# GRU kernel: per-slot DMA semaphores for x loads and output stores merged, and the GpSimd/Vector handshake for the output path recounted

A Trainium2 kernel in raw Bass, reviewed for correctness before it was run.

## The reference

~~~python
import numpy as np
import jax
import jax.numpy as jnp
def _softmax(x, axis=-1):
    return jax.nn.softmax(x, axis=axis)
def _gelu(x):
    return jax.nn.gelu(x, approximate=True)
def _silu(x):
    return jax.nn.silu(x)
def _sigmoid(x):
    return jax.nn.sigmoid(x)
def _layernorm(x, axis=-1, eps=1e-05):
    m = jnp.mean(x, axis=axis, keepdims=True)
    v = jnp.var(x, axis=axis, keepdims=True)
    return (x - m) / jnp.sqrt(v + eps)
def _scatter_add(tgt, idx, src, axis=0):
    return tgt.at[idx].add(src)
def _segment_sum(src, seg, n):
    return jax.ops.segment_sum(src, seg, n)
kernel_name = 'mk_cond_resid_d1_seqx_r2_fb1bed'
def setup_inputs(seed: int=0):
    np.random.seed(seed)
    _w = jnp.asarray
    def _rec_inputs():
        import jax
        import jax.numpy as jnp
        _rk = jax.random.key(seed)
        x = -0.000125 + 0.9999 * jax.random.normal(jax.random.fold_in(_rk, 1), (64, 128, 512), jnp.float32)
        _lenS = 128 - jax.random.randint(jax.random.fold_in(_rk, 7), (64,), 0, max(1, 128 // 4) + 1, jnp.int32)
        _lenS2 = 128 - jax.random.randint(jax.random.fold_in(_rk, 8), (64,), 0, max(1, 128 // 4) + 1, jnp.int32)
        cond_1024 = -0.00493535 + 1.00056 * jax.random.normal(jax.random.fold_in(_rk, 11), (64, 512), jnp.float32)
        return (x, cond_1024)
    x, cond_1024 = _rec_inputs()
    def _L0_cond_setup():
        import jax, jax.numpy as jnp
        import numpy as np
        INPUT_DIM = 512
        HIDDEN_DIM = 512
        CHUNK_SIZE = 4
        def _linear_params(key, fan_in, fan_out):
            kw, kb = jax.random.split(key)
            bound = 1.0 / np.sqrt(fan_in)
            W = jax.random.uniform(kw, (fan_in, fan_out), jnp.float32, -bound, bound)
            b = jax.random.uniform(kb, (fan_out,), jnp.float32, -bound, bound)
            return (W, b)
        def _gru_forward(x, h0, Wz, bz, Wr, br, Wh, bh, Wp, bp):
            B, T, D = x.shape
            t = jnp.arange(T)
            do_prop = ((t + 1) % CHUNK_SIZE == 0) & (t < T - 1)
            xs = jnp.transpose(x, (1, 0, 2))
            def step(h, inp):
                x_t, prop = inp
                comb = jnp.concatenate([x_t, h], axis=-1)
                z = jax.nn.sigmoid(comb @ Wz + bz)
                r = jax.nn.sigmoid(comb @ Wr + br)
                comb2 = jnp.concatenate([x_t, r * h], axis=-1)
                h_cand = jnp.tanh(comb2 @ Wh + bh)
                h_new = (1.0 - z) * h + z * h_cand
                h_next = jnp.where(prop, jnp.tanh(h_new @ Wp + bp), h_new)
                return (h_next, h_new)
            _, ys = jax.lax.scan(step, h0, (xs, do_prop))
            return jnp.transpose(ys, (1, 0, 2))
        key = jax.random.key(seed)
        ks = jax.random.split(key, 6)
        x = jax.random.normal(ks[0], (64, 256, INPUT_DIM), jnp.float32)
        h0 = jax.random.normal(ks[1], (64, HIDDEN_DIM), jnp.float32)
        Wz, bz = _linear_params(ks[2], INPUT_DIM + HIDDEN_DIM, HIDDEN_DIM)
        Wr, br = _linear_params(ks[3], INPUT_DIM + HIDDEN_DIM, HIDDEN_DIM)
        Wh, bh = _linear_params(ks[4], INPUT_DIM + HIDDEN_DIM, HIDDEN_DIM)
        Wp, bp = _linear_params(ks[5], HIDDEN_DIM, HIDDEN_DIM)
        return {'x': x, 'h0': h0, 'Wz': Wz, 'bz': bz, 'Wr': Wr, 'br': br, 'Wh': Wh, 'bh': bh, 'Wp': Wp, 'bp': bp}
    _L0_cond_all = _L0_cond_setup()
    _L0_cond_in = {k: v for k, v in _L0_cond_all.items() if k in ('Wz', 'bz', 'Wr', 'br', 'Wh', 'bh', 'Wp', 'bp')}
    del _L0_cond_all
    return {'x': x, 'cond_1024': cond_1024, 'L0_cond_Wz': _L0_cond_in['Wz'], 'L0_cond_bz': _L0_cond_in['bz'], 'L0_cond_Wr': _L0_cond_in['Wr'], 'L0_cond_br': _L0_cond_in['br'], 'L0_cond_Wh': _L0_cond_in['Wh'], 'L0_cond_bh': _L0_cond_in['bh'], 'L0_cond_Wp': _L0_cond_in['Wp'], 'L0_cond_bp': _L0_cond_in['bp']}
def reference(x, cond_1024, L0_cond_Wz, L0_cond_bz, L0_cond_Wr, L0_cond_br, L0_cond_Wh, L0_cond_bh, L0_cond_Wp, L0_cond_bp):
    import jax
    import jax.numpy as jnp
    def _L0_cond_ref(x, h0, Wz, bz, Wr, br, Wh, bh, Wp, bp):
        import jax, jax.numpy as jnp
        import numpy as np
        INPUT_DIM = 512
        HIDDEN_DIM = 512
        CHUNK_SIZE = 4
        def _linear_params(key, fan_in, fan_out):
            kw, kb = jax.random.split(key)
            bound = 1.0 / np.sqrt(fan_in)
            W = jax.random.uniform(kw, (fan_in, fan_out), jnp.float32, -bound, bound)
            b = jax.random.uniform(kb, (fan_out,), jnp.float32, -bound, bound)
            return (W, b)
        def _gru_forward(x, h0, Wz, bz, Wr, br, Wh, bh, Wp, bp):
            B, T, D = x.shape
            t = jnp.arange(T)
            do_prop = ((t + 1) % CHUNK_SIZE == 0) & (t < T - 1)
            xs = jnp.transpose(x, (1, 0, 2))
            def step(h, inp):
                x_t, prop = inp
                comb = jnp.concatenate([x_t, h], axis=-1)
                z = jax.nn.sigmoid(comb @ Wz + bz)
                r = jax.nn.sigmoid(comb @ Wr + br)
                comb2 = jnp.concatenate([x_t, r * h], axis=-1)
                h_cand = jnp.tanh(comb2 @ Wh + bh)
                h_new = (1.0 - z) * h + z * h_cand
                h_next = jnp.where(prop, jnp.tanh(h_new @ Wp + bp), h_new)
                return (h_next, h_new)
            _, ys = jax.lax.scan(step, h0, (xs, do_prop))
            return jnp.transpose(ys, (1, 0, 2))
        return _gru_forward(x, h0, Wz, bz, Wr, br, Wh, bh, Wp, bp)
    x = x + _L0_cond_ref(x, cond_1024, L0_cond_Wz, L0_cond_bz, L0_cond_Wr, L0_cond_br, L0_cond_Wh, L0_cond_bh, L0_cond_Wp, L0_cond_bp)
    return x
_drawn_inputs = setup_inputs
def setup_inputs(seed=0):
    import zlib
    import numpy as np
    out = dict(_drawn_inputs(seed))
    spreads = {}
    factors = {'L0_cond_bz': 28.431,
     'L0_cond_Wr': 23.515,
     'L0_cond_br': 64.0,
     'L0_cond_bh': 4.394,
     'L0_cond_bp': 7.723}
    for name, (base, spread) in spreads.items():
        noise = np.random.default_rng([zlib.crc32(name.encode()), seed]).standard_normal(out[name].shape)
        drawn = base * np.exp(spread * noise) if base else spread * noise
        out[name] = jnp.asarray(drawn.astype(out[name].dtype))
    for name, factor in factors.items():
        out[name] = (out[name] * factor).astype(out[name].dtype)
    return out
~~~

## The kernel before

This version passed the check below.

~~~python
from contextlib import ExitStack
import concourse.bass as bass
from concourse import mybir
ALU = mybir.AluOpType
ACT = mybir.ActivationFunctionType
F32 = mybir.dt.float32
F32R = mybir.dt.float32r
F16 = mybir.dt.float16
U32 = mybir.dt.uint32
AX_X = mybir.AxisListType.X
ABS_MAX = bass.bass_isa.ReduceOp.absmax
P = 128
CHUNK = 4
RING = 3
X_BANKS = 4
R, Z, C, PROP = range(4)
GATES = 3
EXP_MASK = 0x7F800000
TOP = 14
TINY = 2.0**-80
FILL = [(8, 22, 0), (8, 22, 0), (8, 22, 0), (6, 24, 24)]
def gru_kernel(nc, x, h0, wz, wr, wh, wp, biases, out):
    BLOCKS, _, KC, _, B = x.shape
    H = wp.shape[0]
    D = wr.shape[0] - H
    assert D == H == KC * P
    N = CHUNK * B
    GROUPS = GATES * KC
    PER_GROUP = 3 * KC
    assert sum(map(sum, FILL)) == GROUPS * PER_GROUP
    LOOPS = (BLOCKS - 2) // RING
    PEELED = BLOCKS - LOOPS * RING
    assert PEELED == 2
    rows = "(k p) n -> p k n"
    w_in = {R: wr[0:D, :].rearrange(rows, p=P), Z: wz[0:D, :].rearrange(rows, p=P), C: wh[0:D, :].rearrange(rows, p=P)}
    w_rec = {R: wr[D:, :].rearrange(rows, p=P), Z: wz[D:, :].rearrange(rows, p=P),
             C: wh[D:, :].rearrange(rows, p=P), PROP: wp.rearrange(rows, p=P)}
    with ExitStack() as ctx:
        def sb(name, shape, dt=F32):
            return ctx.enter_context(nc.sbuf_tensor(name, shape, dt))
        def sem(name):
            return ctx.enter_context(nc.semaphore(name))
        win_hi = [sb(f"win_hi{g}", [P, KC, H], F32R) for g in range(GATES)]
        win_lo = [sb(f"win_lo{g}", [P, KC, H], F32R) for g in range(GATES)]
        wrec_hi = [sb(f"wrec_hi{g}", [P, KC, H], F16) for g in range(4)]
        wrec_lo = [sb(f"wrec_lo{g}", [P, KC, H], F16) for g in range(4)]
        bias = sb("bias", [P, 4, KC])
        prop_bias = sb("prop_bias", [P, KC, B])
        x_blk = [sb(f"x_blk{n}", [P, KC, CHUNK, B]) for n in range(RING)]
        x_hi = [sb(f"x_hi{n}", [P, KC, N], F32R) for n in range(RING)]
        x_lo = [sb(f"x_lo{n}", [P, KC, N], F32R) for n in range(RING)]
        x_part = [sb(f"x_part{n}", [P, GATES, KC, CHUNK, B]) for n in range(RING)]
        stage = [sb("stage0", [P, KC, H])[:]] + [
            x_part[n][:, 0:2].rearrange("p g j s b -> p (g j s b)").rearrange("p (k n) -> p k n", k=KC) for n in (1, 2)]
        out_blk = [sb(f"out_blk{n}", [P, KC, CHUNK, B]) for n in range(RING)]
        h_even_odd = [sb("h_even", [P, KC, B]), sb("h_odd", [P, KC, B])]
        h_prop = sb("h_prop", [P, KC, B])
        h_split = sb("h_split", [P, KC, 2, B], F16)
        q_split = sb("q_split", [P, KC, 2, B], F16)
        p_split = sb("p_split", [P, KC, 2, B], F16)
        part = [sb(f"part{g}", [P, KC, B]) for g in range(4)]
        gate = [sb(f"gate{g}", [P, KC, B]) for g in range(4)]
        q_full = sb("q_full", [P, KC, B])
        keep = sb("keep", [P, KC, B])
        new = sb("new", [P, KC, B])
        unscaled = sb("unscaled", [P, KC, B])
        ones = new
        h_unscale_row = sb("h_unscale_row", [P, KC, B])
        HS = 4
        mag = sb("mag", [P, 5])
        mag_all = sb("mag_all", [P, 5])
        pow2 = sb("pow2", [P, 5])
        inv_pow2 = sb("inv_pow2", [P, 5])
        scale = sb("scale", [P, 5])
        unscale = sb("unscale", [P, 5])
        h_scale, h_unscale = scale[:, HS:HS + 1], unscale[:, HS:HS + 1]
        acc = [ctx.enter_context(nc.psum_tensor(f"acc{g}", [P, KC, 2, B], F32)) for g in range(4)]
        x_acc = [ctx.enter_context(nc.psum_tensor(f"x_acc{n}", [P, 2, N], F32)) for n in range(X_BANKS)]
        h0_loaded, bias_loaded = sem("h0_loaded"), sem("bias_loaded")
        w_loaded = [sem(f"w_loaded{n}") for n in range(3)]
        x_loaded = [sem(f"x_loaded{n}") for n in range(RING)]
        out_stored = [sem(f"out_stored{n}") for n in range(RING)]
        mag_ready, mag_reduced = sem("mag_ready"), sem("mag_reduced")
        scale_step, scale_ready, unscale_ready = sem("scale_step"), sem("scale_ready"), sem("unscale_ready")
        win_hi_ready, win_lo_ready = sem("win_hi_ready"), sem("win_lo_ready")
        wrec_hi_ready, wrec_lo_ready = sem("wrec_hi_ready"), sem("wrec_lo_ready")
        ones_ready, rows_ready = sem("ones_ready"), sem("rows_ready")
        x_hi_ready, x_lo_ready = sem("x_hi_ready"), sem("x_lo_ready")
        x_group_summed, x_group_out = sem("x_group_summed"), sem("x_group_out")
        product_done = [sem(f"product_done{g}") for g in range(4)]
        part_ready = [sem(f"part_ready{g}") for g in range(4)]
        gate_summed = [sem(f"gate_summed{g}") for g in range(4)]
        gate_ready = [sem(f"gate_ready{g}") for g in range(4)]
        q_hi_ready, q_full_ready, q_lo_ready = sem("q_hi_ready"), sem("q_full_ready"), sem("q_lo_ready")
        keep_ready, new_ready = sem("keep_ready"), sem("new_ready")
        h_new_ready, h_prop_ready = sem("h_new_ready"), sem("h_prop_ready")
        h_hi_ready, h_lo_ready = sem("h_hi_ready"), sem("h_lo_ready")
        p_hi_ready, p_lo_ready = sem("p_hi_ready"), sem("p_lo_ready")
        out_unscaled, out_ready = sem("out_unscaled"), sem("out_ready")
        WEIGHTS = [(0, R), (0, Z), (0, C), (1, R), (1, Z), (1, C), (1, PROP)]
        def slot(off):
            return off % RING
        def turn(i, off):
            return i + off // RING + 1
        block = ctx.enter_context(nc.Block())
        @block.sync
        def _(sp):
            def load_weight(n):
                rec, g = WEIGHTS[n]
                if n >= 3:
                    was = n - 3
                    if WEIGHTS[was][0]:
                        sp.wait_ge(wrec_hi_ready, was - 2)
                        sp.wait_ge(wrec_lo_ready, was - 2)
                    else:
                        sp.wait_ge(win_hi_ready, was + 1)
                        sp.wait_ge(win_lo_ready, was + 1)
                sp.dma_start(stage[n % 3], (w_rec if rec else w_in)[g]).then_inc(w_loaded[n % 3], 16)
            def load_x(m, n):
                sp.dma_start(x_blk[n][:], x[bass.ds(m, 1)].rearrange("m p k s b -> (m p) k s b")).then_inc(x_loaded[n], 16)
            load_x(0, 0)
            load_weight(0)
            load_weight(1)
            sp.dma_start(h_prop[:], h0).then_inc(h0_loaded, 16)
            sp.dma_start(bias[:], biases).then_inc(bias_loaded, 16)
            load_weight(2)
            load_x(1, 1)
            for n in range(3, 6):
                load_weight(n)
            load_x(2, 2)
            load_weight(6)
            def store_out(m, i, u):
                sp.wait_ge(out_ready, CHUNK * m + CHUNK)
                sp.dma_start(out[bass.ds(m, 1)].rearrange("m p k s b -> (m p) k s b"), out_blk[u][:]).then_inc(out_stored[u], 16)
            with sp.Fori(0, (BLOCKS - RING) // RING) as i:
                for u in range(RING):
                    store_out(RING * i + u, i, u)
                    load_x(RING * i + u + RING, u)
            for m in range((BLOCKS - RING) // RING * RING, BLOCKS):
                store_out(m, m // RING, m % RING)
                if m + RING < BLOCKS:
                    load_x(m + RING, m % RING)
            for n in range(RING):
                sp.wait_ge(out_stored[n], 16 * len(range(n, BLOCKS, RING)))
        @block.gpsimd
        def _(pool):
            for n, col in enumerate([HS, R, Z, C, PROP]):
                pool.wait_ge(mag_ready, n + 1)
                nc.gpsimd.partition_all_reduce(mag_all[:, col:col + 1], mag[:, col:col + 1], P, ABS_MAX).then_inc(mag_reduced, 1)
            def add_x(i, off):
                u, m = slot(off), RING * i + off
                for s in range(CHUNK):
                    t = CHUNK * m + s
                    pool.wait_ge(h_new_ready, t + 1)
                    nc.gpsimd.tensor_tensor(unscaled[:], h_even_odd[s % 2][:], h_unscale_row[:], ALU.mult).then_inc(out_unscaled, 1)
                    if s == 0:
                        pool.wait_ge(out_stored[u], 16 * (turn(i, off) - 1))
                    pool.wait_ge(out_unscaled, t + 1)
                    nc.gpsimd.tensor_tensor(out_blk[u][:, :, s, :], unscaled[:], x_blk[u][:, :, s, :], ALU.add).then_inc(out_ready, 1)
            pool.wait_ge(rows_ready, KC + 1)
            with pool.Fori(0, LOOPS) as i:
                for u in range(RING):
                    add_x(i, u)
            for u in range(PEELED):
                add_x(LOOPS, u)
        @block.scalar
        def _(act):
            def split_x(i, off, q):
                u = slot(off)
                if q == 0:
                    act.wait_ge(x_loaded[u], 16 * turn(i, off))
                nc.scalar.copy(x_hi[u][:, q, :], x_blk[u][:, q, :, :].rearrange("p s b -> p (s b)")).then_inc(x_hi_ready, 1)
            def copy_group(i, off, n):
                m, u = RING * i + off, slot(off)
                act.wait_ge(x_group_summed, GROUPS * m + n + 1)
                g, j = divmod(n, KC)
                nc.scalar.activation(x_part[u][:, g, j, :, :].rearrange("p s b -> p (s b)"), x_acc[n % X_BANKS][:, 0, :],
                                     ACT.Identity, bias=bias[:, g, j:j + 1]).then_inc(x_group_out, 1)
            for q in range(KC):
                split_x(0, 0, q)
            for n, (rec, g) in enumerate(WEIGHTS[:GATES]):
                act.wait_ge(w_loaded[n % 3], 16)
                nc.scalar.copy(win_hi[g][:], stage[n % 3]).then_inc(win_hi_ready, 1)
            act.wait_ge(bias_loaded, 16)
            def split_rec(n):
                g = WEIGHTS[n][1]
                act.wait_ge(w_loaded[n % 3], 16 * (n // 3 + 1))
                act.wait_ge(scale_ready, n - GATES + 2)
                nc.scalar.activation(wrec_hi[g][:], stage[n % 3], ACT.Copy, scale=scale[:, g:g + 1]).then_inc(wrec_hi_ready, 1)
            for n in range(4):
                copy_group(0, 0, n)
            for q in range(KC):
                split_x(0, 1, q)
            split_rec(3)
            for n in range(4, 8):
                copy_group(0, 0, n)
            split_rec(4)
            for n in range(8, 12):
                copy_group(0, 0, n)
            split_rec(5)
            split_rec(6)
            def squash(g, func, count):
                act.wait_ge(gate_summed[g], count)
                nc.scalar.activation(gate[g][:], gate[g][:], func).then_inc(gate_ready[g], 1)
            def steps(i, off, x_next=True, x_split=True):
                m = RING * i + off
                done = issued = 0
                for s in range(CHUNK):
                    t = CHUNK * m + s
                    gaps = FILL[s]
                    def copy_finished(gap):
                        nonlocal done, issued
                        issued += gaps[gap]
                        while x_next and done < issued // PER_GROUP:
                            copy_group(i, off + 1, done)
                            done += 1
                    squash(R, ACT.Sigmoid, t + 1)
                    copy_finished(0)
                    squash(Z, ACT.Sigmoid, t + 1)
                    squash(C, ACT.Tanh, t + 1)
                    if x_split:
                        split_x(i, off + 2, s)
                    copy_finished(1)
                    if s == CHUNK - 1 and x_next:
                        squash(PROP, ACT.Tanh, m + 1)
                        copy_finished(2)
            with act.Fori(0, LOOPS) as i:
                for u in range(RING):
                    steps(i, u)
            steps(LOOPS, 0, x_split=False)
            steps(LOOPS, 1, x_next=False, x_split=False)
        @block.vector
        def _(dve):
            def flat(ap):
                return ap.rearrange("p k b -> p (k b)")
            def split_x(off, n, q):
                u = slot(off)
                dve.wait_ge(x_hi_ready, n + 1)
                nc.vector.tensor_tensor(x_lo[u][:, q, :], x_blk[u][:, q, :, :].rearrange("p s b -> p (s b)"),
                                        x_hi[u][:, q, :].bitcast(F32), ALU.subtract).then_inc(x_lo_ready, 1)
            steps_done = [0]
            def small(ins):
                steps_done[0] += 1
                ins.then_inc(scale_step, 1)
                dve.wait_ge(scale_step, steps_done[0])
            def magnitude(col, src, least):
                small(nc.vector.tensor_reduce(mag[:, col:col + 1], src, AX_X, ALU.max, apply_absolute_value=True))
                nc.vector.tensor_scalar(mag[:, col:col + 1], mag[:, col:col + 1], least, None, ALU.max).then_inc(mag_ready, 1)
            def make_scale(col, n):
                one = slice(col, col + 1)
                dve.wait_ge(mag_reduced, n)
                small(nc.vector.tensor_scalar(pow2[:, one].bitcast(U32), mag_all[:, one].bitcast(U32), EXP_MASK, None,
                                              ALU.bitwise_and))
                small(nc.vector.tensor_scalar(inv_pow2[:, one].bitcast(U32), pow2[:, one].bitcast(U32), EXP_MASK, None,
                                              ALU.bitwise_xor))
                nc.vector.tensor_scalar(scale[:, one], inv_pow2[:, one], 2.0 ** (TOP - 1), None, ALU.mult).then_inc(scale_ready, 1)
                if col == HS:
                    nc.vector.tensor_scalar(unscale[:, one], pow2[:, one], 2.0**-TOP, None, ALU.mult).then_inc(unscale_ready, 1)
                    dve.wait_ge(unscale_ready, 1)
                else:
                    nc.vector.tensor_scalar(unscale[:, one], pow2[:, one], h_unscale, 2.0**-TOP, ALU.mult,
                                            ALU.mult).then_inc(unscale_ready, 1)
            for q in range(KC):
                split_x(0, q, q)
            for n in range(GATES):
                g = WEIGHTS[n][1]
                dve.wait_ge(win_hi_ready, n + 1)
                nc.vector.tensor_tensor(win_lo[g][:], stage[n % 3], win_hi[g][:].bitcast(F32), ALU.subtract).then_inc(win_lo_ready, 1)
                if n == 1:
                    dve.wait_ge(h0_loaded, 16)
                    magnitude(HS, flat(h_prop[:]), 1.0)
            make_scale(HS, 1)
            dve.wait_ge(scale_ready, 1)
            nc.vector.tensor_scalar(h_prop[:], h_prop[:], h_scale, None, ALU.mult).then_inc(h_prop_ready, 1)
            dve.wait_ge(h_prop_ready, 1)
            nc.vector.tensor_copy(h_split[:, :, 0, :], h_prop[:]).then_inc(h_hi_ready, 1)
            dve.wait_ge(h_hi_ready, 1)
            nc.vector.tensor_tensor(h_split[:, :, 1, :], h_prop[:], h_split[:, :, 0, :], ALU.subtract).then_inc(h_lo_ready, 1)
            def split_rec(n):
                g = WEIGHTS[n][1]
                dve.wait_ge(wrec_hi_ready, n - GATES + 1)
                nc.vector.scalar_tensor_tensor(out=wrec_lo[g][:].rearrange("p k n -> p (k n)"),
                                               in0=stage[n % 3].rearrange("p k n -> p (k n)"), scalar=scale[:, g:g + 1],
                                               in1=wrec_hi[g][:].rearrange("p k n -> p (k n)"), op0=ALU.mult,
                                               op1=ALU.subtract).then_inc(wrec_lo_ready, 1)
            def rec_scale(n):
                g = WEIGHTS[n][1]
                dve.wait_ge(w_loaded[n % 3], 16 * (n // 3 + 1))
                magnitude(g, stage[n % 3].rearrange("p k n -> p (k n)"), TINY)
                make_scale(g, n - GATES + 2)
            rec_scale(3)
            split_rec(3)
            for q in range(KC):
                split_x(1, KC + q, q)
            for n in range(4, 7):
                rec_scale(n)
                split_rec(n)
            dve.wait_ge(bias_loaded, 16)
            nc.vector.memset(ones[:], 1.0).then_inc(ones_ready, 1)
            dve.wait_ge(ones_ready, 1)
            for j in range(KC):
                nc.vector.tensor_scalar(prop_bias[:, j, :], ones[:, j, :], bias[:, PROP, j:j + 1], None, ALU.mult).then_inc(rows_ready, 1)
            nc.vector.tensor_scalar(h_unscale_row[:], ones[:], h_unscale, None, ALU.mult).then_inc(rows_ready, 1)
            dve.wait_ge(rows_ready, KC + 1)
            def sum_gate(g, count, added):
                dve.wait_ge(product_done[g], count)
                nc.vector.scalar_tensor_tensor(out=part[g][:], in0=acc[g][:, :, 0, :], scalar=unscale[:, g:g + 1], in1=added,
                                               op0=ALU.mult, op1=ALU.add).then_inc(part_ready[g], 1)
                dve.wait_ge(part_ready[g], count)
                nc.vector.scalar_tensor_tensor(out=gate[g][:], in0=acc[g][:, :, 1, :], scalar=unscale[:, g:g + 1], in1=part[g][:],
                                               op0=ALU.mult, op1=ALU.add).then_inc(gate_summed[g], 1)
            def steps(i, off, last=False, x_split=True):
                m, u = RING * i + off, slot(off)
                for s in range(CHUNK):
                    t = CHUNK * m + s
                    prop = s == CHUNK - 1 and not last
                    h_in = h_prop if s == 0 else h_even_odd[(s - 1) % 2]
                    h_out = h_even_odd[s % 2]
                    if s == 0:
                        dve.wait_ge(x_group_out, GROUPS * (m + 1))
                    sum_gate(R, t + 1, x_part[u][:, R, :, s, :])
                    dve.wait_ge(gate_ready[R], t + 1)
                    nc.vector.tensor_tensor(q_split[:, :, 0, :], gate[R][:], h_in[:], ALU.mult).then_inc(q_hi_ready, 1)
                    nc.vector.tensor_tensor(q_full[:], gate[R][:], h_in[:], ALU.mult).then_inc(q_full_ready, 1)
                    dve.wait_ge(q_hi_ready, t + 1)
                    dve.wait_ge(q_full_ready, t + 1)
                    nc.vector.tensor_tensor(q_split[:, :, 1, :], q_full[:], q_split[:, :, 0, :], ALU.subtract).then_inc(q_lo_ready, 1)
                    sum_gate(Z, t + 1, x_part[u][:, Z, :, s, :])
                    sum_gate(C, t + 1, x_part[u][:, C, :, s, :])
                    dve.wait_ge(gate_ready[Z], t + 1)
                    nc.vector.scalar_tensor_tensor(out=keep[:], in0=gate[Z][:], scalar=-1.0, in1=h_in[:], op0=ALU.add,
                                                   op1=ALU.mult).then_inc(keep_ready, 1)
                    dve.wait_ge(gate_ready[C], t + 1)
                    nc.vector.scalar_tensor_tensor(out=new[:], in0=gate[C][:], scalar=h_scale, in1=gate[Z][:], op0=ALU.mult,
                                                   op1=ALU.mult).then_inc(new_ready, 1)
                    dve.wait_ge(keep_ready, t + 1)
                    dve.wait_ge(new_ready, t + 1)
                    split = p_split if prop else h_split
                    hi_ready, n_hi = (p_hi_ready, m + 1) if prop else (h_hi_ready, t + 2)
                    lo_ready = p_lo_ready if prop else h_lo_ready
                    nc.vector.tensor_tensor(split[:, :, 0, :], new[:], keep[:], ALU.subtract).then_inc(hi_ready, 1)
                    dve.wait_ge(out_ready, t)
                    nc.vector.tensor_tensor(h_out[:], new[:], keep[:], ALU.subtract).then_inc(h_new_ready, 1)
                    dve.wait_ge(hi_ready, n_hi)
                    dve.wait_ge(h_new_ready, t + 1)
                    nc.vector.tensor_tensor(split[:, :, 1, :], h_out[:], split[:, :, 0, :], ALU.subtract).then_inc(lo_ready, 1)
                    if x_split:
                        split_x(off + 2, KC * (m + 2) + s, s)
                    if prop:
                        sum_gate(PROP, m + 1, prop_bias[:])
                        dve.wait_ge(gate_ready[PROP], m + 1)
                        nc.vector.tensor_scalar(h_split[:, :, 0, :], gate[PROP][:], h_scale, None, ALU.mult).then_inc(h_hi_ready, 1)
                        nc.vector.tensor_scalar(h_prop[:], gate[PROP][:], h_scale, None, ALU.mult).then_inc(h_prop_ready, 1)
                        dve.wait_ge(h_hi_ready, t + 2)
                        dve.wait_ge(h_prop_ready, m + 2)
                        nc.vector.tensor_tensor(h_split[:, :, 1, :], h_prop[:], h_split[:, :, 0, :], ALU.subtract).then_inc(h_lo_ready, 1)
            with dve.Fori(0, LOOPS) as i:
                for u in range(RING):
                    steps(i, u)
            steps(LOOPS, 0, x_split=False)
            steps(LOOPS, 1, last=True, x_split=False)
        @block.tensor
        def _(pe):
            def x_products(i, off):
                m, u = RING * i + off, slot(off)
                pe.wait_ge(x_hi_ready, KC * (m + 1))
                pe.wait_ge(x_lo_ready, KC * (m + 1))
                for n in range(GROUPS):
                    g, j = divmod(n, KC)
                    cols = slice(j * P, (j + 1) * P)
                    if not isinstance(m, int) or m * GROUPS + n >= X_BANKS:
                        pe.wait_ge(x_group_out, GROUPS * m + n + 1 - X_BANKS)
                    pairs = [(w, v, k) for k in range(KC)
                             for w, v in ((win_hi, x_hi), (win_hi, x_lo), (win_lo, x_hi))]
                    for c, (w, v, k) in enumerate(pairs):
                        mm = nc.tensor.matmul(x_acc[n % X_BANKS][:, 0, :], w[g][:, k, cols], v[u][:, k, :],
                                              start=c == 0, stop=c == PER_GROUP - 1)
                        if c == PER_GROUP - 1:
                            mm.then_inc(x_group_summed, 1)
                        yield
            def issue(products, count):
                for _ in range(count):
                    next(products)
            def recurrent(g, split, hi_ready, lo_ready, count):
                if hi_ready:
                    pe.wait_ge(hi_ready, count)
                for k in range(KC):
                    for j in range(KC):
                        nc.tensor.matmul(acc[g][:, j, 0, :], wrec_lo[g][:, k, j * P:(j + 1) * P], split[:, k, 0, :],
                                         start=k == 0 and j == 0, stop=False, skip_group_check=True)
                if lo_ready:
                    pe.wait_ge(lo_ready, count)
                for k in range(KC):
                    for j in range(KC):
                        mm = nc.tensor.matmul(acc[g][:, j, :, :].rearrange("p a b -> p (a b)"), wrec_hi[g][:, k, j * P:(j + 1) * P],
                                              split[:, k, :, :].rearrange("p a b -> p (a b)"),
                                              start=False, stop=k == KC - 1, skip_group_check=True)
                mm.then_inc(product_done[g], 1)
            first = x_products(0, 0)
            for g in range(GATES):
                pe.wait_ge(win_hi_ready, g + 1)
                pe.wait_ge(win_lo_ready, g + 1)
                issue(first, KC * PER_GROUP)
            pe.wait_ge(wrec_hi_ready, 4)
            pe.wait_ge(wrec_lo_ready, 4)
            def steps(i, off, last=False):
                m = RING * i + off
                x_next = None if last else x_products(i, off + 1)
                for s in range(CHUNK):
                    t = CHUNK * m + s
                    gaps = (0, 0, 0) if last else FILL[s]
                    recurrent(R, h_split, h_hi_ready, h_lo_ready, t + 1)
                    recurrent(Z, h_split, None, None, None)
                    issue(x_next, gaps[0])
                    recurrent(C, q_split, q_hi_ready, q_lo_ready, t + 1)
                    issue(x_next, gaps[1])
                    if s == CHUNK - 1 and not last:
                        recurrent(PROP, p_split, p_hi_ready, p_lo_ready, m + 1)
                        issue(x_next, gaps[2])
            with pe.Fori(0, LOOPS) as i:
                for u in range(RING):
                    steps(i, u)
            steps(LOOPS, 0)
            steps(LOOPS, 1, last=True)
def kernel(x, cond_1024, L0_cond_Wz, L0_cond_bz, L0_cond_Wr, L0_cond_br, L0_cond_Wh, L0_cond_bh, L0_cond_Wp, L0_cond_bp):
    import numpy as np
    import concourse.bacc as bacc
    from concourse.bass_utils import run_bass_kernel_spmd
    B, T, D = x.shape
    kc, blocks = D // P, T // CHUNK
    x = np.asarray(x)
    x_laid = x.reshape(B, blocks, CHUNK, kc, P).transpose(1, 4, 3, 2, 0)
    h0_laid = np.asarray(cond_1024).reshape(B, kc, P).transpose(2, 1, 0)
    biases = np.stack([np.asarray(b).reshape(kc, P).T for b in (L0_cond_br, L0_cond_bz, L0_cond_bh, L0_cond_bp)], axis=1)
    given = {"x": x_laid, "h0": h0_laid, "wz": L0_cond_Wz, "wr": L0_cond_Wr, "wh": L0_cond_Wh, "wp": L0_cond_Wp, "biases": biases}
    arrays = {f"{n}_dram": np.ascontiguousarray(np.asarray(a)) for n, a in given.items()}
    nc = bacc.Bacc("TRN2", target_bir_lowering=False, num_devices=1)
    args = [nc.dram_tensor(n, a.shape, mybir.dt.from_np(a.dtype), kind="ExternalInput").ap() for n, a in arrays.items()]
    out = nc.dram_tensor("out_dram", x_laid.shape, F32, kind="ExternalOutput").ap()
    gru_kernel(nc, *args, out)
    result = run_bass_kernel_spmd(nc, [arrays], core_ids=[0])
    got = result.results[0]["out_dram"]
    return np.ascontiguousarray(got.transpose(4, 0, 3, 2, 1)).reshape(B, T, D)
~~~

## The change

The change saves semaphores and shortens a wait in the recurrence. Each ring slot now has one semaphore, `slot_moved[n]`, that counts its x load and its output store together, so a slot's turn is open once `32 * turn + 16` has arrived. `out_unscaled` is primed by a memset of `unscaled`. The Vector engine can then wait for GpSimd's read of the hidden state, the multiply, instead of the later add before it rewrites `h_even_odd`.

~~~diff
--- before.py
+++ after.py
@@ -77,10 +77,9 @@
         acc = [ctx.enter_context(nc.psum_tensor(f"acc{g}", [P, KC, 2, B], F32)) for g in range(4)]
         x_acc = [ctx.enter_context(nc.psum_tensor(f"x_acc{n}", [P, 2, N], F32)) for n in range(X_BANKS)]
         h0_loaded, bias_loaded = sem("h0_loaded"), sem("bias_loaded")
         w_loaded = [sem(f"w_loaded{n}") for n in range(3)]
-        x_loaded = [sem(f"x_loaded{n}") for n in range(RING)]
-        out_stored = [sem(f"out_stored{n}") for n in range(RING)]
+        slot_moved = [sem(f"slot_moved{n}") for n in range(RING)]
         mag_ready, mag_reduced = sem("mag_ready"), sem("mag_reduced")
         scale_step, scale_ready, unscale_ready = sem("scale_step"), sem("scale_ready"), sem("unscale_ready")
         win_hi_ready, win_lo_ready = sem("win_hi_ready"), sem("win_lo_ready")
         wrec_hi_ready, wrec_lo_ready = sem("wrec_hi_ready"), sem("wrec_lo_ready")
@@ -99,10 +98,10 @@
         out_unscaled, out_ready = sem("out_unscaled"), sem("out_ready")
         WEIGHTS = [(0, R), (0, Z), (0, C), (1, R), (1, Z), (1, C), (1, PROP)]
         def slot(off):
             return off % RING
-        def turn(i, off):
-            return i + off // RING + 1
+        def moved(i, off):
+            return 32 * (i + off // RING) + 16
         block = ctx.enter_context(nc.Block())
         @block.sync
         def _(sp):
             def load_weight(n):
@@ -116,9 +115,9 @@
                         sp.wait_ge(win_hi_ready, was + 1)
                         sp.wait_ge(win_lo_ready, was + 1)
                 sp.dma_start(stage[n % 3], (w_rec if rec else w_in)[g]).then_inc(w_loaded[n % 3], 16)
             def load_x(m, n):
-                sp.dma_start(x_blk[n][:], x[bass.ds(m, 1)].rearrange("m p k s b -> (m p) k s b")).then_inc(x_loaded[n], 16)
+                sp.dma_start(x_blk[n][:], x[bass.ds(m, 1)].rearrange("m p k s b -> (m p) k s b")).then_inc(slot_moved[n], 16)
             load_x(0, 0)
             load_weight(0)
             load_weight(1)
             sp.dma_start(h_prop[:], h0).then_inc(h0_loaded, 16)
@@ -128,21 +127,21 @@
             for n in range(3, 6):
                 load_weight(n)
             load_x(2, 2)
             load_weight(6)
-            def store_out(m, i, u):
+            def store_out(m, u):
                 sp.wait_ge(out_ready, CHUNK * m + CHUNK)
-                sp.dma_start(out[bass.ds(m, 1)].rearrange("m p k s b -> (m p) k s b"), out_blk[u][:]).then_inc(out_stored[u], 16)
+                sp.dma_start(out[bass.ds(m, 1)].rearrange("m p k s b -> (m p) k s b"), out_blk[u][:]).then_inc(slot_moved[u], 16)
             with sp.Fori(0, (BLOCKS - RING) // RING) as i:
                 for u in range(RING):
-                    store_out(RING * i + u, i, u)
+                    store_out(RING * i + u, u)
                     load_x(RING * i + u + RING, u)
             for m in range((BLOCKS - RING) // RING * RING, BLOCKS):
-                store_out(m, m // RING, m % RING)
+                store_out(m, m % RING)
                 if m + RING < BLOCKS:
                     load_x(m + RING, m % RING)
             for n in range(RING):
-                sp.wait_ge(out_stored[n], 16 * len(range(n, BLOCKS, RING)))
+                sp.wait_ge(slot_moved[n], 32 * len(range(n, BLOCKS, RING)))
         @block.gpsimd
         def _(pool):
             for n, col in enumerate([HS, R, Z, C, PROP]):
                 pool.wait_ge(mag_ready, n + 1)
@@ -153,12 +152,14 @@
                     t = CHUNK * m + s
                     pool.wait_ge(h_new_ready, t + 1)
                     nc.gpsimd.tensor_tensor(unscaled[:], h_even_odd[s % 2][:], h_unscale_row[:], ALU.mult).then_inc(out_unscaled, 1)
                     if s == 0:
-                        pool.wait_ge(out_stored[u], 16 * (turn(i, off) - 1))
-                    pool.wait_ge(out_unscaled, t + 1)
+                        pool.wait_ge(slot_moved[u], moved(i, off))
+                    pool.wait_ge(out_unscaled, t + 2)
                     nc.gpsimd.tensor_tensor(out_blk[u][:, :, s, :], unscaled[:], x_blk[u][:, :, s, :], ALU.add).then_inc(out_ready, 1)
+            nc.gpsimd.memset(unscaled[:], 0.0).then_inc(out_unscaled, 1)
             pool.wait_ge(rows_ready, KC + 1)
+            pool.wait_ge(out_unscaled, 1)
             with pool.Fori(0, LOOPS) as i:
                 for u in range(RING):
                     add_x(i, u)
             for u in range(PEELED):
@@ -167,9 +168,9 @@
         def _(act):
             def split_x(i, off, q):
                 u = slot(off)
                 if q == 0:
-                    act.wait_ge(x_loaded[u], 16 * turn(i, off))
+                    act.wait_ge(slot_moved[u], moved(i, off))
                 nc.scalar.copy(x_hi[u][:, q, :], x_blk[u][:, q, :, :].rearrange("p s b -> p (s b)")).then_inc(x_hi_ready, 1)
             def copy_group(i, off, n):
                 m, u = RING * i + off, slot(off)
                 act.wait_ge(x_group_summed, GROUPS * m + n + 1)
@@ -338,9 +339,9 @@
                     split = p_split if prop else h_split
                     hi_ready, n_hi = (p_hi_ready, m + 1) if prop else (h_hi_ready, t + 2)
                     lo_ready = p_lo_ready if prop else h_lo_ready
                     nc.vector.tensor_tensor(split[:, :, 0, :], new[:], keep[:], ALU.subtract).then_inc(hi_ready, 1)
-                    dve.wait_ge(out_ready, t)
+                    dve.wait_ge(out_unscaled, t + 1)
                     nc.vector.tensor_tensor(h_out[:], new[:], keep[:], ALU.subtract).then_inc(h_new_ready, 1)
                     dve.wait_ge(hi_ready, n_hi)
                     dve.wait_ge(h_new_ready, t + 1)
                     nc.vector.tensor_tensor(split[:, :, 1, :], h_out[:], split[:, :, 0, :], ALU.subtract).then_inc(lo_ready, 1)
~~~

## The check

The check is the build for the chip, then a run in the instruction-level simulator with its race detector on. The run must end, and the outputs must be finite and agree with the reference within bounds. The ways it can end:

A. it passes
B. a data race: two accesses to the same memory (SBUF, PSUM or DRAM) that nothing orders, a PSUM bank conflict among them
C. a semaphore race: a wait that different increments can meet, or an increment or clear that is not ordered with a wait and can change what the wait sees
D. deadlock or hang: instructions wait on each other for ever, whether the build finds the cycle, the simulator stops, or the run times out
E. NaN or inf turns up in an output or on the way
F. wrong values: finite, but they differ from the reference by more than the check allows
G. a read of memory that was never written or still holds another tile's data, or an access out of bounds
H. the build refuses the kernel: no space, an operand or instruction that the hardware rules do not allow, or a check of the builder such as low-precision accumulation
I. the chip stops the program with an error

## The review, before the run

Sizes: BLOCKS = 32, CHUNK = 4, RING = 3, LOOPS = 10, PEELED = 2, so t runs from 0 to 127.

**`slot_moved[u]` counts.** The first load brings 16. Then `store_out(m, u)` and `load_x(m + RING, u)` are issued back to back, and both can be in flight on one semaphore.
- The waits in ACT and Pool are `32 * (i + off // RING) + 16`: 16, 48, 80 and so on.
- 48 needs the first load, the store and the second load, all complete.
- The next store of that slot waits for `out_ready`. That depends on Pool's own wait for 48, and through x_hi, PE, x_part and DVE on ACT's wait. No later increment can arrive early.
- The closing waits are 32 × 11, 32 × 11 and 32 × 10, which match the loads plus stores per slot. The merge is safe.

**x_blk and out_blk.** A reload of `x_blk[u]` follows `sp.wait_ge(out_ready, CHUNK * m + CHUNK)`, so all four adds have read it. `out_blk[u]` is rewritten only after the older store is counted. Both are safe.

**Deadlock.** ACT at block m now also waits for the store of block m-1. That store needs only adds whose h is already produced. DVE at t waits for `out_unscaled >= t + 1`, which is the memset plus multiplies 0 to t-1. Multiply t-1 needs h of step t-1, already written. At t = 0 the memset suffices. There is no cycle.

**h_even_odd.** Step t overwrites the buffer that multiply t-2 read. The new wait covers multiply t-1, so this is safe with a step to spare.

**`out_unscaled`.** After multiply t it stands at t + 2, which is what Pool awaits before the add, so that read after write is closed. The memset is ordered before multiply 0 by `pool.wait_ge(out_unscaled, 1)`.

**`unscaled`, the place of least trust.** It is one buffer, written by multiply t and read by add t, both on GpSimd. What orders the read in add t-1 before the write in multiply t?
- In the old kernel: add t-1 increments `out_ready` to t, DVE waits `dve.wait_ge(out_ready, t)` before `h_new_ready`, and Pool waits `h_new_ready >= t + 1` before multiply t. The old wait protected h_even_odd and, through this chain, `unscaled` as well.
- In the new kernel: DVE waits for `out_unscaled >= t + 1`, which multiply t-1 satisfies before add t-1 has run. `out_ready` is now read only by SP, once per block.
- With t = 1: multiply 0 brings the count to 2, add 0 starts reading `unscaled`, and DVE passes its wait for 2 and raises `h_new_ready` to 2. Pool may then issue multiply 1 into `unscaled`. No semaphore wait covers the completion of add 0.

Only Pool's program order is left. The Trainium skill (GPSIMD Engine Reference) says completion gates whoever waits on the semaphore and does not hold back the next Pool instruction. Both operations are elementwise, so each core touches only its own partitions and values would probably survive. A detector that asks for a semaphore between same-engine accesses would still report the write after read.

The rest of the kernel gives no example of an unsynchronised same-engine reuse. It keeps a separate `part` per gate, and every other scratch reuse (`keep`, `new`, `q_full`) is closed by a wait. The remaining doubt is whether the detector accepts in-order write after read on one engine.

**Numerics, shapes, space.** The arithmetic is unchanged. The memset is a plain fp32 SBUF write, and there are fewer semaphores. Nothing is newly read before it is written.

Chances: A 34%, B 54%, C 7%, D 2%, E 0.5%, F 1%, G 0.5%, H 0.5%, I 0.5%.

Forecast: B.

## The result

The version failed with a data race.

~~~text
RaceCondition: Single-core race (core 0)
WRITE(unscaled) without proper synchronization with prior op READ(unscaled) which is Pool instruction #14, but this WRITE is only synchronized with Pool instructions through #13.
Prior Instruction I-187 :  PL TensorTensor wait:S[out_unscaled]>=R[Pool_tmp_184] out=[dt.float32@out_blk0_set:[[1024, 128], [256, 4], [1, 64]]] in=[dt.float32@unscaled_set:[[256, 128], [1, 256]], dt.float32@x_blk0_set:[[1024, 128], [256, 4], [1, 64]]] op=AluOpType.add  update:S[out_ready]++1
Current Instruction I-189 :  PL TensorTensor wait:S[h_new_ready]>=R[Pool_tmp_184] out=[dt.float32@unscaled_set:[[256, 128], [1, 256]]] in=[dt.float32@h_odd_set:[[256, 128], [1, 256]], dt.float32@h_unscale_row_set:[[256, 128], [1, 256]]] op=AluOpType.mult  update:S[out_unscaled]++1
~~~

## The repair

A later version passed the same check. Against the failing version:

~~~diff
--- before.py
+++ after.py
@@ -129,7 +129,7 @@
             load_x(2, 2)
             load_weight(6)
             def store_out(m, u):
-                sp.wait_ge(out_ready, CHUNK * m + CHUNK)
+                sp.wait_ge(out_ready, CHUNK * m + CHUNK + 1)
                 sp.dma_start(out[bass.ds(m, 1)].rearrange("m p k s b -> (m p) k s b"), out_blk[u][:]).then_inc(slot_moved[u], 16)
             with sp.Fori(0, (BLOCKS - RING) // RING) as i:
                 for u in range(RING):
@@ -154,11 +154,11 @@
                     nc.gpsimd.tensor_tensor(unscaled[:], h_even_odd[s % 2][:], h_unscale_row[:], ALU.mult).then_inc(out_unscaled, 1)
                     if s == 0:
                         pool.wait_ge(slot_moved[u], moved(i, off))
-                    pool.wait_ge(out_unscaled, t + 2)
+                    pool.wait_ge(out_unscaled, t + 1)
                     nc.gpsimd.tensor_tensor(out_blk[u][:, :, s, :], unscaled[:], x_blk[u][:, :, s, :], ALU.add).then_inc(out_ready, 1)
-            nc.gpsimd.memset(unscaled[:], 0.0).then_inc(out_unscaled, 1)
+            nc.gpsimd.memset(unscaled[:], 0.0).then_inc(out_ready, 1)
             pool.wait_ge(rows_ready, KC + 1)
-            pool.wait_ge(out_unscaled, 1)
+            pool.wait_ge(out_ready, 1)
             with pool.Fori(0, LOOPS) as i:
                 for u in range(RING):
                     add_x(i, u)
@@ -340,7 +340,7 @@
                     hi_ready, n_hi = (p_hi_ready, m + 1) if prop else (h_hi_ready, t + 2)
                     lo_ready = p_lo_ready if prop else h_lo_ready
                     nc.vector.tensor_tensor(split[:, :, 0, :], new[:], keep[:], ALU.subtract).then_inc(hi_ready, 1)
-                    dve.wait_ge(out_unscaled, t + 1)
+                    dve.wait_ge(out_ready, t + 1)
                     nc.vector.tensor_tensor(h_out[:], new[:], keep[:], ALU.subtract).then_inc(h_new_ready, 1)
                     dve.wait_ge(hi_ready, n_hi)
                     dve.wait_ge(h_new_ready, t + 1)
~~~

## Which parts matter

Each of these was run through the same check:

- only the part of the repair at lines 132 to 132 (from `sp.wait_ge(out_ready, CHUNK * m + CHUNK)`) of the failing version: failed with a data race, as before
- only the part of the repair at lines 157 to 161 (from `pool.wait_ge(out_unscaled, t + 2)`) of the failing version: deadlocked ("DeadlockException: Deadlock detected! / simulate(): machine quiescent with 43 timeline(s) still parked — deadlock: /   core 0 I-178: parked on SemWait { wait: SyncWait { sync_type: semaphore, id: 144, ant_name: Some("h_new_ready"), wait_mode: sem_ge_reg, wait_value: None, wait_reg: Some("Pool_tmp_175") }, receive_overhead_ns: 35 }")
- only the part of the repair at lines 343 to 343 (from `dve.wait_ge(out_unscaled, t + 1)`) of the failing version: deadlocked ("DeadlockException: Deadlock detected! / simulate(): machine quiescent with 43 timeline(s) still parked — deadlock: /   core 0 I-178: parked on SemWait { wait: SyncWait { sync_type: semaphore, id: 144, ant_name: Some("h_new_ready"), wait_mode: sem_ge_reg, wait_value: None, wait_reg: Some("Pool_tmp_175") }, receive_overhead_ns: 35 }")
- the repair without its part at lines 132 to 132 (from `sp.wait_ge(out_ready, CHUNK * m + CHUNK)`) of the failing version: read memory that it had not written, or went out of bounds ("RuntimeError: Attempt to read data for sbuf tensor out_blk0 (id: 35) accessed memory that's partially uninitialized")
- the repair without its part at lines 157 to 161 (from `pool.wait_ge(out_unscaled, t + 2)`) of the failing version: deadlocked ("DeadlockException: Deadlock detected! / simulate(): machine quiescent with 43 timeline(s) still parked — deadlock: /   core 0 I-178: parked on SemWait { wait: SyncWait { sync_type: semaphore, id: 144, ant_name: Some("h_new_ready"), wait_mode: sem_ge_reg, wait_value: None, wait_reg: Some("Pool_tmp_175") }, receive_overhead_ns: 35 }")
- the repair without its part at lines 343 to 343 (from `dve.wait_ge(out_unscaled, t + 1)`) of the failing version: deadlocked ("DeadlockException: Deadlock detected! / simulate(): machine quiescent with 43 timeline(s) still parked — deadlock: /   core 0 I-178: parked on SemWait { wait: SyncWait { sync_type: semaphore, id: 144, ant_name: Some("h_new_ready"), wait_mode: sem_ge_reg, wait_value: None, wait_reg: Some("Pool_tmp_175") }, receive_overhead_ns: 35 }")

## Why

**The fault.** The scratch buffer `unscaled` exists once, and GpSimd uses it twice per step. Multiply t writes it: `nc.gpsimd.tensor_tensor(unscaled[:], h_even_odd[s % 2][:], h_unscale_row[:], ALU.mult)`. Add t reads it and raises `out_ready`. The next write, multiply t+1, must come after that read.

Before the change, a chain through another engine ordered the two. Add t-1 raised `out_ready` to t. DVE waited on `dve.wait_ge(out_ready, t)` before writing `h_out` and raising `h_new_ready` to t + 1. Multiply t waited for `h_new_ready` at t + 1. The wait looked like protection for `h_even_odd` alone, but it also closed the reuse of `unscaled`.

The change replaced it with `dve.wait_ge(out_unscaled, t + 1)`. The memset gives one count and multiplies 0 to t-1 give t, so multiply t-1 satisfies the wait. Add t-1 comes after that multiply and is not counted. DVE can raise `h_new_ready`, and multiply t has its only semaphore, while nothing has confirmed the end of add t-1.

The tool names this pair. The prior operation is a Pool add that reads `unscaled` and writes `out_blk0`. The current one is a Pool multiply that reads `h_odd` and writes `unscaled`. The add is Pool instruction #14, and the multiply is synchronised only through #13. That fits a chain ending at the multiply just before the add. Reading `h_odd` means an odd s, in slot 0.

**The repair.** The curing line is `dve.wait_ge(out_ready, t + 1)`. With the memset now counted on `out_ready`, t + 1 means the memset plus adds 0 to t-1. Add t-1 is again ordered before multiply t. This is a real ordering and does not merely quiet the check. It also gives up the shorter wait, since DVE again waits for the add.

The other lines keep the counts consistent:
- Lines 157 to 161 move the memset's increment from `out_unscaled` to `out_ready`, wait for it there, and lower the add's wait to t + 1.
- Line 132 becomes `CHUNK * m + CHUNK + 1`, because `out_ready` now starts one higher.

**The partial runs.** Line 132 alone raced as before, as it does not touch the chain. In the four runs that took only one of line 343 and lines 157 to 161, the semaphore DVE waits on was never primed. In code order, DVE's wait stands before its increment of `h_new_ready`; on Pool, multiply 0 waits for `h_new_ready` at 1 and stands before the first increment of the semaphore that DVE waits on, since the memset's increment went to the other one. At t = 0 DVE needs a count of 1, which only multiply 0 or add 0 can give, and multiply 0 waits for DVE. The parked wait on `h_new_ready` agrees.

The repair without line 132 let the store of block 0 count the memset as an add. It could start after three adds, and it read a partly unwritten `out_blk0`.

**Unrelated lines.** The merged `slot_moved` semaphores remain unchanged in the version that passed. The memset's zeros do not matter, because multiply 0 overwrites all of `unscaled`; only its increment counts.

A smaller repair would restore `dve.wait_ge(out_ready, t)` in the failing version and leave the rest alone (not run).

## On a chip

Probably only the checker objects: the Trainium skill's GPSIMD Engine Reference says that core k serves its own 16 partitions of every instruction and starts the next instruction when its share of the last is finished, and both operations here are elementwise over the same partitions. The same page says consecutive Pool instructions are no barrier between cores, so the safety rests on that partition split and not on any wait. No run on a chip is shown.

## The review in hindsight

The forecast was right, for the reason the tool gave. The deciding step was the question "What orders the read in add t-1 before the write in multiply t?", asked of the old kernel first. It showed that the removed wait "protected h_even_odd and, through this chain, `unscaled` as well".

Counting t = 1 then showed the new wait met by multiply 0 while add 0 could still be reading. The review also noted that `out_ready` was left with SP as its only reader, which shows that DVE no longer waits on it.

The 34% kept for a pass came from one open point, whether the detector accepts in-order write after read on one engine. The code shown could not settle it; the run did, for two GpSimd instructions.

## What to carry to other kernels

When a wait is swapped for an earlier one, list every buffer that the old wait ordered, including those ordered through a chain over another engine. A wait that seems to guard one buffer may also be the only thing that keeps a scratch buffer from being overwritten while it is read. Two GpSimd instructions in program order were not enough for the race detector: a write after a read needed a semaphore path from the reader's completion or an explicit drain between the two. When a priming increment moves to another semaphore, recount every wait on both, since five of the six partial repairs here deadlocked or stored too early.
